# A change to a kernel

A Trainium2 kernel in raw Bass. Each change is traced through the code before it is run; then its result is given, and at the end why.

## The inputs

From the reference program:

~~~python
kernel_name = 'mk_metaformer_d4_conv_nchw256_r4_7f9c5d'
~~~

The reference program's inputs, by name, type and shape:

~~~text
x: float32 [2, 64, 64, 64]
L0_conv_Wa: float32 [64, 64]
L0_conv_ba: float32 [64]
L0_conv_Wb: float32 [64, 64]
L0_conv_bb: float32 [64]
L0_conv_Wg: float32 [64, 64]
L0_conv_bg: float32 [64]
L0_conv_Wo: float32 [64, 64]
L0_conv_bo: float32 [64]
L0_ffn_router_w: float32 [8, 64]
L0_ffn_w1: float32 [8, 64, 64]
L0_ffn_b1: float32 [8, 64]
L0_ffn_w2: float32 [8, 64, 64]
L0_ffn_b2: float32 [8, 64]
L1_conv_w: float32 [8, 72, 8]
L1_conv_b: float32 [64]
L1_ffn_W_gat: float32 [64, 16]
L1_ffn_att_src: float32 [4, 4]
L1_ffn_att_dst: float32 [4, 4]
L1_ffn_b_gat: float32 [16]
L1_ffn_ln_gamma: float32 [16]
L1_ffn_ln_beta: float32 [16]
L1_ffn_W1: float32 [4, 64, 128]
L1_ffn_b1: float32 [4, 128]
L1_ffn_W2: float32 [4, 128, 64]
L1_ffn_b2: float32 [4, 64]
L1_ffn_edge_index: int32 [2, 262144]
L2_conv_qkv_w: float32 [192, 64]
L2_conv_qkv_b: float32 [192]
L2_conv_dwc_w: float32 [64, 1, 5, 5]
L2_conv_dwc_b: float32 [64]
L2_conv_norm_w: float32 [64]
L2_conv_proj_w: float32 [64, 64]
L2_conv_proj_b: float32 [64]
L2_ffn_Wg: float32 [64, 8]
L2_ffn_bg: float32 [8]
L2_ffn_W1: float32 [8, 64, 256]
L2_ffn_b1: float32 [8, 256]
L2_ffn_W2: float32 [8, 256, 64]
L2_ffn_b2: float32 [8, 64]
L3_conv_dw_weight: float32 [64, 1, 7, 7]
L3_conv_dk_w1: float32 [16, 64]
L3_conv_dk_b1: float32 [16]
L3_conv_dk_w2: float32 [196, 16]
L3_conv_dk_b2: float32 [196]
L3_conv_cg_w1: float32 [16, 64]
L3_conv_cg_b1: float32 [16]
L3_conv_cg_w2: float32 [64, 16]
L3_conv_cg_b2: float32 [64]
L3_ffn_router_w: float32 [8, 64]
L3_ffn_w1: float32 [8, 64, 64]
L3_ffn_b1: float32 [8, 64]
L3_ffn_w2: float32 [8, 64, 64]
L3_ffn_b2: float32 [8, 64]
~~~

## The kernel

This version passes the check below. Parts that the changes do not touch are left out, as marked.

~~~python
from contextlib import ExitStack
import concourse.bass as bass
from concourse import mybir
F32 = mybir.dt.float32
I32 = mybir.dt.int32
BF16 = mybir.dt.bfloat16
ALU = mybir.AluOpType
ACT = mybir.ActivationFunctionType
AX = mybir.AxisListType.X
P = 128
B, C, IMG = 2, 64, 64
TOK = B * IMG * IMG
NT = TOK // P
TPB = NT // B
# ... lines 15 to 23 left out
HEADS, GE = 4, 4
TAPS = 32
ROW = HEADS * GE + HEADS
ACC = ROW + HEADS
# ... lines 28 to 30 left out
def program(nc, d, out, scratch, stages):
    with ExitStack() as ctx:
        def sb(name, shape, dt=F32, c=ctx):
            return c.enter_context(nc.sbuf_tensor(name, shape, dt))
        def sem(name):
            return ctx.enter_context(nc.semaphore(name))
# ... lines 37 to 44 left out
        gates = sb("gates", [P, NT, 8])
# ... lines 46 to 58 left out
        W = {}
# ... lines 60 to 62 left out
        def wt(stage, name, shape, dt=F32):
            n = 1
            for s in shape[1:]:
# ... lines 66 to 71 left out
            ap = wmem[r][0:shape[0], at:at + words]
            if dt is not F32:
                ap = ap.bitcast(dt)
            if len(shape) == 3:
                ap = ap.rearrange("p (a b) -> p a b", b=shape[2])
            if len(shape) == 4:
                ap = ap.rearrange("p (a b c) -> p a b c", b=shape[2], c=shape[3])
# ... lines 79 to 83 left out
        def bcast_row(ap, n=P):
            return ap.rearrange("(o n) -> o n", o=1).broadcast_to([n, ap.shape[0]])
# ... lines 86 to 92 left out
        for s in range(8):
# ... lines 94 to 104 left out
            if s in FFN:
# ... lines 106 to 120 left out
                if s == 3:
                    load(s, wt(s, "w_gat", [P, 32]), d["L1_ffn_W_gat"])
                    for n in ("att_src", "att_dst", "b_gat", "ln_gamma", "ln_beta"):
# ... lines 124 to 184 left out
        has = spare(NT)
        start_f = spare(NT)
        start_i = spare(NT, I32)
        end_i = spare(NT, I32)
        part_i = spare(NT, I32)
        part_f = spare(NT)
        cont = spare(NT)
# ... lines 192 to 213 left out
        with region() as r:
            hid = sb("hid", [P, RING, 2, 512], F32, r)
            gate_parts = sb("gate_parts", [P, TPB, 2, 32], BF16, r)
# ... lines 217 to 236 left out
        with region() as r:
            src_i = sb("src_i", [P, EPP + 2 * WIN], I32, r)
            same = pos_all[:, :].bitcast(F32)
            a_dst_e = sb("a_dst_e", [P, EPP, HEADS], F32, r)
            idx_ring = sb("idx_ring", [P, 2, WIN], I32, r)
            rows = sb("rows", [P, 2, WIN, ROW], F32, r)
            h_tok = sb("h_tok", [P, NT, ROW], F32, r)
            a_dst = sb("a_dst", [P, NT, HEADS], F32, r)
            first_i = sb("first_i", [P, 1], I32, r)
            first_f = sb("first_f", [P, 1], F32, r)
            last_dst = sb("last_dst", [P, 2], F32, r)
            prev_dst = sb("prev_dst", [P, 2], F32, r)
            join = sb("join", [P, 2], F32, r)
            last = sb("last", [P, 3, ROW], F32, r)
            last_t = sb("last_t", [ROW, 8, P + 1], F32, r)
            carry = sb("carry", [P, ACC], F32, r)
            carry_b = sb("carry_b", [P, 3, ACC], BF16, r)
            spec_row = sb("spec_row", [P, ROW], F32, r)
            e_spec = sb("e_spec", [P, NT, HEADS], F32, r)
            spec_off = sb("spec_off", [P, NT], F32, r)
            with region() as q:
                dst_i = sb("dst_i", [P, EPP], I32, q)
                dst_f = sb("dst_f", [P, EPP], F32, q)
                sorted_e = packed
            with region() as q:
                z = packed[:, HEADS * GE * WIN:HEADS * GE * WIN + WIN * HEADS].bitcast(F32).rearrange("p (w h) -> p w h", w=WIN)
                e4 = sb("e4", [P, HEADS, WIN], F32, q)
                restart = sb("restart", [P, WIN], F32, q)
                runmax = sb("runmax", [P, 2, HEADS, WIN + 1], F32, q)
                expo = sb("expo", [P, 2, HEADS, WIN], F32, q)
                scale = sb("scale", [P, 2, 2, HEADS, WIN], F32, q)
                msg = packed[:, 0:HEADS * GE * WIN].bitcast(F32).rearrange("p (h e w) -> p h e w", h=HEADS, e=GE)
                sums = sb("sums", [P, 2, WIN, ACC], F32, q)
        with region() as r:
            sb("below_tok_end", [P, EPP + 2 * WIN], F32, r)
# ... lines 272 to 277 stand in the diff
            tmp = sb("tmp", [P, NT, ROW], F32, r)
            sc1 = sb("sc1", [P, NT], F32, r)
            sc2 = sb("sc2", [P, NT], F32, r)
        sems = {}
        def S(name):
            if name not in sems:
                sems[name] = sem(name)
# ... lines 285 to 290 stand in the diff
        last_stage = max(stages)
        def steps(st, name):
            if name in ("centred", "squared", "var", "std", "rstd", "rstd_back", "chan"):
                return 8
            if name == "y_ready":
                return 8 if st in FFN else 0
            if name == "x_sum":
                return 8 if st in (1, 7) else 0
            if name in ("img_low", "img_up"):
                return 8 if st in (2, 4, 6) else 0
            if name == "conv":
                return 16 if st in (2, 4, 6) else 0
            if name == "conv_add":
                return CONV_ADDS if st in (2, 4, 6) else 0
            if name in ("conv_below", "img_zero"):
                return int(st in (2, 4, 6))
            if st not in FFN:
                return 0
            if name in ("up", "hid"):
                return 16 * FFN[st][0] * FFN[st][1] // P
            if name == "down":
                return 8 * FFN[st][0] * FFN[st][1] // P
            if name in ("gate_rows", "gate_rows_t"):
                return 8
            if name in ("spread", "scaled"):
                return 16 * min(FFN[st][0] * FFN[st][1] // P, FFN[st][0])
            if name == "router":
                return 2 * int(st != 3)
            if name in ("gate_parts", "gate_in", "gate_exp"):
                return 2
            return int(name in ("ffn_spread", "parts_clear"))
        def at(st, name):
            return sum(steps(e, name) for e in stages if e < st)
# ... lines 324 to 327 left out
        def group(n):
            return slice(n * 512, (n + 1) * 512)
# ... lines 330 to 364 left out
        def ln_root(a, st, n):
# ... lines 366 to 368 left out
            nc.scalar.activation(r, ln_bank(st, n)[:, 0:P], ACT.Sqrt, bias=eps[:, e:e + 1]).then_inc(S("std"), 1)
        def ln_recip(v, st, n):
            v.wait_ge(S("std"), at(st, "std") + n + 1)
            v.reciprocal(rstd[:, n % 2, :], rstd[:, n % 2, :]).then_inc(S("rstd"), 1)
# ... lines 373 to 412 left out
        def ffn_tensor(pe, st):
# ... lines 414 to 419 left out
            def up(i):
# ... lines 421 to 425 left out
                for b in range(2):
                    h = slice(b * C, (b + 1) * C)
# ... lines 428 to 436 left out
            def spread(s):
# ... lines 438 to 442 left out
                for b in range(2):
                    r = slice(32 * b, 32 * b + 3 * E)
# ... lines 445 to 447 left out
            def down(i):
                n, k = divmod(i, NH)
                if k == 0:
                    if n >= 1:
                        pe.wait_ge(S("y_ready"), at(st, "y_ready") + n)
                    for j in range(3):
                        for b in range(2):
                            r = slice(32 * b, 32 * b + 3 * E)
# ... lines 456 to 491 left out
        def ffn_scalar(a, st):
            E, HD, _ = FFN[st]
            NH = E * HD // P
            def gate_exp(h):
                m = gs[1][:, h * TPB:(h + 1) * TPB]
                a.wait_ge(S("gate_in"), at(st, "gate_in") + h + 1)
                nc.scalar.activation(m, m, ACT.Exp).then_inc(S("gate_exp"), 1)
# ... lines 499 to 528 left out
        def gate_vector(v, link, st):
            E = FFN[st][0]
            n = TPB * E
            order = (order8 if E == 8 else order4)[:, :].unsqueeze(1).broadcast_to([P, TPB, E])
            def part(g, h):
                return g[:, h * n:(h + 1) * n].rearrange("p (t e) -> p t e", e=E)
            def each(g, h):
                return gs[g][:, h * TPB:(h + 1) * TPB]
            def bc(m):
                return m.unsqueeze(2).broadcast_to([P, TPB, E])
            def largest(h):
# ... lines 540 to 542 left out
                else:
                    v.wait_ge(S("router"), at(st, "router") + h + 1)
                    values = bank[4 + h][:, 0:n].rearrange("p (t e) -> p t e", e=E)
                    if st == 5:
                        link(v.tensor_tensor(d, values, W[st, "bg"].unsqueeze(1).broadcast_to([P, TPB, E]), ALU.add))
                        values = d
                link(v.tensor_reduce(each(0, h), values, AX, ALU.max))
                link(v.tensor_tensor(d, values, bc(each(0, h)), ALU.subtract))
                link(v.scalar_tensor_tensor(eq, d, 0.0, order, ALU.is_ge, ALU.mult))
                link(v.tensor_reduce(each(2, h), eq, AX, ALU.max))
                link(v.tensor_tensor(one, eq, bc(each(2, h)), ALU.is_equal))
                link(v.scalar_tensor_tensor(rest, one, 2 * NEG, d, ALU.mult, ALU.add))
                link(v.tensor_reduce(each(0, h), rest, AX, ALU.max))
                link(v.tensor_copy(each(1, h), each(0, h)))
                v.sem_inc(S("gate_in"), 1)
            def second(h):
# ... lines 559 to 561 left out
                link(v.tensor_reduce(each(2, h), eq, AX, ALU.max))
                link(v.tensor_tensor(two, eq, bc(each(2, h)), ALU.is_equal))
            def shares(h):
# ... lines 565 to 567 left out
                link(v.reciprocal(each(3, h), each(3, h)))
# ... lines 569 to 572 left out
                parts = gate_parts[:, h * TPB // 2:(h + 1) * TPB // 2, :, :].rearrange("p t b e -> p (t b) e")
                for i in range(3):
                    link(v.tensor_copy(parts[:, :, i * E:(i + 1) * E], G))
                    if i < 2:
                        link(v.tensor_tensor(G, G, parts[:, :, i * E:(i + 1) * E], ALU.subtract))
# ... lines 578 to 584 left out
        def ffn_spread(v, link, st):
# ... lines 586 to 592 left out
            link(v.tensor_copy(W[st, "spread"].rearrange("p (e w) -> p e w", w=w), expert_of.unsqueeze(2).broadcast_to([C, E, w])))
            for i in range(3):
                link(v.tensor_copy(b2_parts[:, i, :], b2))
                if i < 2:
                    link(v.tensor_tensor(b2, b2, b2_parts[:, i, :], ALU.subtract))
            link(v.memset(gate_parts[:, :, :, 3 * E:32], 0.0))
            v.sem_inc(S("ffn_spread"), 1)
        def ffn_vector(v, link, st, meanwhile=None):
# ... lines 601 to 613 left out
            for s in range(8 * NS + 8 // KS + 1):
# ... lines 615 to 622 left out
                if s < 8 * NS:
                    for b in range(2):
# ... lines 625 to 627 left out
                        v.tensor_tensor(blocks, blocks, bank[4 + b][:, :].unsqueeze(1).broadcast_to([P, KS, 512]), ALU.mult).then_inc(S("scaled"), 1)
                if behind(2) is not None:
                    ready(behind(2))
                if st != 7:
                    if behind(6) is not None:
                        ln_recip(v, st + 1, behind(6))
                    if behind(8) is not None:
                        n = behind(8)
                        ln_scale(v, st + 1, n)
                        if st == 5:
                            v.wait_ge(S("chan"), at(6, "chan") + n + 1)
                            v.tensor_reduce(pool8[:, n:n + 1], n_pair[:, group(n)], AX, ALU.add).then_inc(S("s6_pool8"), 1)
# ... lines 640 to 731 left out
        def conv_vector(v, link, st, between=None, after=None):
# ... lines 733 to 854 left out
        def l0_vector(v, link):
            v.wait_ge(*weights_in(0))
            x = x_pair[:, :].rearrange("p (h w) -> p h w", w=IMG)
            link(v.tensor_tensor(x, x, W[0, "bo"].unsqueeze(1).broadcast_to([P, IMG, IMG]), ALU.add))
# ... lines 859 to 862 left out
            for b in range(B):
                for g in range(8 * b, 8 * b + 8):
# ... lines 865 to 868 left out
                    v.tensor_tensor(b_h[:, c0:c0 + 8, :], bank[g % 2][C:P, :].rearrange("p (i l) -> p i l", l=C),
                                    W[0, "bb"][C:P].unsqueeze(1).broadcast_to([C, 8, C]), ALU.add).then_inc(S("s0_b"), 1)
# ... lines 871 to 884 left out
        def l2_tensor(pe):
            pe.wait_ge(*weights_in(4))
            for n in range(8):
                pe.wait_ge(S("chan"), at(4, "chan") + n + 1)
                for g in (2 * n, 2 * n + 1):
                    if g >= 2:
                        pe.wait_ge(S("s4_qkv"), g - 1)
                    for t in range(2):
                        for b in range(B):
                            r = slice(b * C, (b + 1) * C)
# ... lines 895 to 899 left out
                for b in range(B):
                    r = slice(b * C, (b + 1) * C)
                    m = nc.tensor.matmul(bank[4 + n % 2][r, :], W[4, "qkv"][r, 2 * C:], n_pair[r, group(n)], start=True, stop=True)
                m.then_inc(S("s4_v_t"), 1)
            def between(g):
                if g >= 8:
# ... lines 906 to 909 left out
                    for t in range(4):
                        T = 2 * (4 * n + t)
                        m = nc.tensor.transpose(bank[4 + n % 2][:, t * P:(t + 1) * P], sq_tok[:, T:T + 2, :].rearrange("p b c -> p (b c)"), ident[:, :])
                    m.then_inc(S("s4_q_t"), 1)
                if g == 12:
                    pe.wait_ge(S("s4_k"), 2)
                    for b in range(B):
                        for t in range(TPB):
                            m = nc.tensor.matmul(bank[6][b * C:(b + 1) * C, 0:C + 1], k_tok[:, 2 * t + b, :], v_tok[:, 2 * t + b, :], start=(t == 0), stop=(t == TPB - 1))
# ... lines 919 to 924 left out
            def att(n):
# ... lines 926 to 928 left out
                for t in range(4):
                    for b in range(B):
                        r = slice(b * C, (b + 1) * C)
# ... lines 932 to 941 left out
            def proj(n):
# ... lines 943 to 945 left out
                for b in range(B):
                    r = slice(b * C, (b + 1) * C)
# ... lines 948 to 959 left out
        def feature(j):
            kind, h = FEATURES[j]
            part = slice(h * TPB, (h + 1) * TPB)
            return kind, h, (k_tok if kind == "k" else q_tok)[:, part, :], sq_tok[:, part, :], ssq[:, int(kind == "q"), part]
        def features_scalar(a, i):
# ... lines 965 to 972 left out
            if 3 <= i < 7:
                kind, b, _, _, w = feature(i - 3)
                a.wait_ge(S(f"s4_{kind}_ssq"), b + 1)
                nc.scalar.activation(w, w, ACT.Sqrt).then_inc(S(f"s4_{kind}_norm"), 1)
        def features_vector(v, link, g):
            if 1 <= g < 5:
                kind, b, _, u, w = feature(g - 1)
                v.wait_ge(S(f"s4_{kind}_sq"), b + 1)
                link(v.tensor_reduce(w, u, AX, ALU.add))
                v.sem_inc(S(f"s4_{kind}_ssq"), 1)
            if 4 <= g < 8:
# ... lines 984 to 986 left out
                link(v.reciprocal(w, w))
                link(v.tensor_tensor(t if kind == "k" else u, t, w.unsqueeze(2).broadcast_to([P, TPB, C]), ALU.mult))
                v.sem_inc(S(f"s4_{kind}"), 1)
        def l2_scalar(a):
# ... lines 991 to 1002 left out
            for k in range(15):
                if k < 8:
                    T = slice(8 * k, 8 * k + 8)
                    a.wait_ge(S("s4_att"), k + 1)
                    nc.scalar.activation(q_tok[:, T, :], k_tok[:, T, :], ACT.Square).then_inc(S("s4_att_sq"), 1)
                if 0 <= k - 1 < 8:
                    w = ssq[:, 1, 8 * (k - 1):8 * k]
                    a.wait_ge(S("s4_att_ms"), k)
                    nc.scalar.activation(w, w, ACT.Sqrt).then_inc(S("s4_att_rms"), 1)
# ... lines 1012 to 1016 left out
        def l2_vector(v, link):
            v.wait_ge(*weights_in(4))
            link(v.memset(qkv_tok[:, :, 3 * C:], 1.0))
            link(v.tensor_tensor(W[4, "conv"], W[4, "proj"].unsqueeze(1).broadcast_to([P, 18, C]),
                                 W[4, "dwc"].unsqueeze(2).broadcast_to([P, 18, C]), ALU.mult))
            v.sem_inc(S("s4_conv_w"), 1)
            bias = W[4, "qkv_b"].unsqueeze(1).unsqueeze(1).broadcast_to([P, 2, 2, 3 * C])
# ... lines 1024 to 1043 left out
            def evacuate(n):
# ... lines 1045 to 1049 left out
                link(v.reciprocal(w, w))
                v.tensor_tensor(dst, src[:, :, :, 0:C], w.unsqueeze(3).broadcast_to([P, 4, 2, C]), ALU.mult).then_inc(S("s4_att"), 1)
            def mean_square(n):
                w = ssq[:, 1, 8 * n:8 * n + 8]
                v.wait_ge(S("s4_att_sq"), n + 1)
                link(v.tensor_reduce(w, q_tok[:, 8 * n:8 * n + 8, :], AX, ALU.add))
                v.tensor_scalar(w, w, 1.0 / C, 1e-5, ALU.mult, ALU.add).then_inc(S("s4_att_ms"), 1)
            def normed(n):
# ... lines 1058 to 1060 left out
                link(v.reciprocal(w, w))
                v.tensor_tensor(att_flat[:, n % 2, :].rearrange("p (t c) -> p t c", c=C), t, w.unsqueeze(2).broadcast_to([P, 8, C]), ALU.mult).then_inc(S("s4_att_done"), 1)
# ... lines 1063 to 1078 left out
        def l3_tensor(pe):
            pe.wait_ge(*weights_in(6))
            pe.wait_ge(S("s6_pool"), 1)
            for i, w in enumerate(("dk_w1", "cg_w1")):
                for b in range(B):
                    r = slice(b * C, (b + 1) * C)
# ... lines 1085 to 1109 left out
        def l3_vector(v, link):
            v.wait_ge(S("s6_pool8"), 8)
            link(v.tensor_reduce(pooled[:, :], pool8[:, :], AX, ALU.add))
# ... lines 1113 to 1115 left out
            link(v.tensor_copy(hid_rep[:, :, :], hid16[:, 0, :].unsqueeze(2).broadcast_to([16, B, P])))
# ... lines 1117 to 1120 left out
            for h in range(2):
                p = slice(h * C, (h + 1) * C)
# ... lines 1123 to 1131 left out
            for b in range(B):
                some = fused[:, b, :].rearrange("p (x n) -> p x n", x=4)[:, 0:3, 0:6]
                link(v.tensor_tensor(diag[:, b, :, :].rearrange("p (x n) c -> p x n c", x=4)[:, 0:3, 0:6, :],
                                     ident2[:, :].unsqueeze(1).unsqueeze(1).broadcast_to([P, 3, 6, C]),
                                     some.unsqueeze(3).broadcast_to([P, 3, 6, C]), ALU.mult))
# ... lines 1137 to 1142 left out
            for b in range(B):
                p = slice(b * C, (b + 1) * C)
# ... lines 1145 to 1158 left out
        def split_position(v, step, pos, part, tmp, tmp_i):
            quot, rest, off = tmp
# ... lines 1161 to 1165 left out
            step(v.tensor_tensor(part, part, off, ALU.subtract))
# ... lines 1167 to 1176 left out
        def graph_tensor(pe):
            for t in range(TPB):
# ... lines 1179 to 1183 left out
            nc.tensor.transpose(bank[3][0:NT, 0:P], part_f[:, :], ident[:, :]).then_inc(S("s3_lists_t"), 1)
            for q in range(16):
                pe.wait_ge(S("s3_list_rows"), 1)
                if q >= 4:
                    pe.wait_ge(S("s3_list_of"), q - 3)
                nc.tensor.matmul(bank[4 + q % 4][:, :], ones_b[0:NT, :], list_rows[:, q * 512:(q + 1) * 512], start=True, stop=True).then_inc(S("s3_list_t"), 1)
            pe.wait_ge(S("s3_last"), 1)
            for i in range(3):
                m = nc.tensor.transpose(bank[2][0:ROW, i * P:(i + 1) * P], last[:, i, :], ident[:, :])
            m.then_inc(S("s3_last_t"), 1)
            pe.wait_ge(S("s3_across"), 1)
            nc.tensor.transpose(bank[3][:, 0:ROW], last_t[0:ROW, 4, 1:P + 1], ident[0:ROW, 0:ROW])
            nc.tensor.transpose(bank[3][:, 32:32 + ROW], last_t[0:ROW, 0, 1:P + 1], ident[0:ROW, 0:ROW]).then_inc(S("s3_carry_t"), 1)
            pe.wait_ge(S("s3_list_of"), 16)
            pe.wait_ge(S("s3_carry"), 1)
            for q in range(4):
                for T in range(16 * q, 16 * q + 16):
                    for i in range(3):
                        m = nc.tensor.matmul(bank[4 + q][:, T % 16 * ACC:(T % 16 + 1) * ACC], list_of[:, T * P:(T + 1) * P], carry_b[:, i, :], start=(i == 0), stop=(i == 2))
                m.then_inc(S("s3_carried_t"), 1)
        def graph_scalar(a):
            def window(i, b):
                a.wait_ge(S("s3_expo"), 2 * i + b + 1)
                nc.scalar.activation(scale[:, b, :, :, :], expo[:, :, :, :], ACT.Exp).then_inc(S("s3_scale"), 1)
            pairs = pairs_in_use(a)
            with a.Fori(0, NW // 2) as i:
                with a.If(i < pairs):
                    for b in range(2):
                        window(i, b)
            a.wait_ge(S("s3_across_in"), 1)
            nc.scalar.activation(last_t[0:ROW, 2, 1:P + 1], last_t[0:ROW, 1, 1:P + 1], ACT.Exp).then_inc(S("s3_across_exp"), 1)
            nc.scalar.activation(last_t[0:ROW, 3, 1:P + 1], last_t[0:ROW, 5, 1:P + 1], ACT.Exp).then_inc(S("s3_across_exp"), 1)
# ... lines 1216 to 1225 stand in the diff
            v.wait_ge(S("col_iota"), 1)
            link(v.memset(src_i[:, EPP:EPP + 2 * WIN], 0))
            link(v.tensor_scalar(src_i[:, 0:EPP], sorted_e, TOK - 1, None, ALU.bitwise_and))
            link(v.tensor_scalar(dst_i[:, :], sorted_e, 13, None, ALU.logical_shift_right))
            link(v.tensor_scalar(dst_f[:, :], dst_i[:, :], -float(KEY_BASE), None, ALU.add))
            link(v.scalar_tensor_tensor(same[:, :], dst_f[:, :], float(TOK), dst_f[:, :], ALU.is_lt, ALU.mult))
            link(v.scalar_tensor_tensor(same[:, :], col_iota, span[:, 0:1], same[:, :], ALU.is_lt, ALU.mult))
            link(v.tensor_reduce(last_dst[:, 0:1], same[:, :], AX, ALU.max))
            link(v.tensor_copy(last_dst[:, 1:2], last_dst[:, 0:1]))
            v.sem_inc(S("s3_last_dst"), 1)
            link(v.tensor_tensor(same[:, 1:EPP], dst_f[:, 1:EPP], dst_f[:, 0:EPP - 1], ALU.is_equal))
            link(v.tensor_scalar(first_f[:, :], dst_f[:, 0:1], float(TOK - 1), None, ALU.min))
            link(v.tensor_copy(first_i[:, :], first_f[:, :]))
            link(v.tensor_tensor(join[:, 1:2], dst_f[:, 0:1], last_dst[:, 0:1], ALU.is_equal))
            link(v.memset(same[:, 0:1], 0.0))
            v.sem_inc(S("s3_idx_all"), 1)
            for b in range(2):
                link(v.tensor_copy(idx_ring[:, b, :], src_i[:, b * WIN:(b + 1) * WIN]))
                v.sem_inc(S("s3_idx"), 1)
        def places_vector(v, link):
            v.wait_ge(S("starts_t"), 1)
            link(v.tensor_copy(starts, bank[5][:, 256:256 + NB]))
            link(v.tensor_copy(total, bank[5][:, 256 + NB:257 + NB]))
            link(v.tensor_tensor(counted, ends[:, 1:NB + 1], starts, ALU.subtract))
            link(v.tensor_copy(seg_base[:, :], starts[:, 0:NT]))
            link(v.tensor_copy(seg_size[:, :], counted[:, 0:NT]))
            link(v.tensor_copy(spec_n, counted[:, NT:NB]))
            link(v.tensor_scalar(limits, list_w, float(2 * WIN * P), None, ALU.mult))
            link(v.memset(limits[:, 0:1], -1.0))
            link(v.tensor_scalar(limits, limits, total, None, ALU.is_lt))
            link(v.tensor_reduce(span[:, 1:2], limits, AX, ALU.add))
# ... lines 1257 to 1263 left out
            link(v.reciprocal(span[:, 1:2], span[:, 0:1]))
            link(v.tensor_scalar(span[:, 2:3], span[:, 0:1], -1.0, None, ALU.mult))
            link(v.tensor_scalar(span[:, 3:4], span[:, 0:1], -1.0, float(EPP), ALU.mult, ALU.add))
            link(v.tensor_scalar(has[:, :], seg_size[:, :], 0.0, None, ALU.is_gt))
            link(v.tensor_scalar(start_f[:, :], has[:, :], -1.0, -1.0e9, ALU.add, ALU.mult))
# ... lines 1269 to 1276 left out
            link(v.tensor_copy(end_i[:, :], start_f[:, :]))
            link(v.tensor_scalar(cont[:, :], part_f[:, :], span[:, 0:1], None, ALU.mult))
            link(v.tensor_tensor(cont[:, :], seg_base[:, :], cont[:, :], ALU.is_lt))
            link(v.tensor_tensor(cont[:, :], cont[:, :], has[:, :], ALU.mult))
# ... lines 1281 to 1288 left out
        def graph_vector(v, link):
            H16 = HEADS * GE
            def rep(ap, n):
                return ap.unsqueeze(1).broadcast_to([P, NT, n])
            v.wait_ge(*weights_in(3))
            v.wait_ge(S("s3_h_t"), 1)
            for i in range(2):
                link(v.tensor_copy(h_tok[:, :, 0:H16].rearrange("p (b t) f -> p t b f", b=B)[:, 16 * i:16 * i + 16, :, :],
                                   bank[i][:, :].rearrange("p (t b f) -> p t b f", b=B, f=H16)))
            prod16 = a_dst_e[:, 0:NT * GE, :].rearrange("p (t g) h -> p t (g h)", g=GE)
            for att, dst in (("att_src", h_tok[:, :, H16:ROW]), ("att_dst", a_dst[:, :, :])):
                link(v.tensor_tensor(prod16, h_tok[:, :, 0:H16], rep(W[3, att], H16), ALU.mult))
                link(v.tensor_reduce(dst, prod16.rearrange("p t (h g) -> p t h g", g=GE), AX, ALU.add))
            v.sem_inc(S("s3_tok"), 1)
            v.wait_ge(S("s3_lists_t"), 1)
            link(v.tensor_tensor(list_rows.rearrange("t (u p) -> t u p", p=P), bank[3][0:NT, 0:P].unsqueeze(1).broadcast_to([NT, NT, P]),
                                 ident[0:NT, 0:NT].unsqueeze(2).broadcast_to([NT, NT, P]), ALU.mult))
# ... lines 1306 to 1312 left out
            for h in range(HEADS):
# ... lines 1314 to 1317 left out
            def window(i, b, first=False):
# ... lines 1319 to 1327 left out
                step(v.tensor_tensor(z[:, :, :], rows[:, b, :, H16:ROW], a_dst_e[:, at, :], ALU.add))
# ... lines 1329 to 1332 left out
                for h in range(HEADS):
                    step(v.tensor_tensor_scan(runmax[:, b, h, 1:WIN + 1], restart[:, :], e4[:, h, :], runmax[:, prev, h, WIN:WIN + 1], ALU.add, ALU.max))
                step(v.tensor_tensor(expo[:, 0, :, :], runmax[:, b, :, 0:WIN], restart[:, :].unsqueeze(1).broadcast_to([P, HEADS, WIN]), ALU.add))
                step(v.tensor_tensor(expo[:, 0, :, :], expo[:, 0, :, :], runmax[:, b, :, 1:WIN + 1], ALU.subtract))
                step(v.tensor_tensor(expo[:, 1, :, :], e4[:, :, :], runmax[:, b, :, 1:WIN + 1], ALU.subtract))
                v.sem_inc(S("s3_expo"), 1)
                v.wait_ge(S("s3_scale"), g + 1)
                step(v.tensor_tensor(msg[:, :, :, :], rows[:, b, :, 0:H16].rearrange("p c (h t) -> p h t c", t=GE),
                                     scale[:, b, 1, :, :].unsqueeze(2).broadcast_to([P, HEADS, GE, WIN]), ALU.mult))
                if not first:
                    v.wait_ge(s_yout[b], i * 16)
                for f in range(ROW):
                    h = f // GE if f < H16 else f - H16
                    val = msg[:, h, f % GE, :] if f < H16 else scale[:, b, 1, h, :]
                    step(v.tensor_tensor_scan(sums[:, b, :, f], scale[:, b, 0, h, :], val, sums[:, prev, WIN - 1, f:f + 1], ALU.mult, ALU.add))
                step(v.tensor_copy(sums[:, b, :, ROW:ACC].rearrange("p c h -> p h c"), runmax[:, b, :, 1:WIN + 1]))
# ... lines 1349 to 1360 left out
            link(v.tensor_copy(last[:, 0, :], end[:, 0:ROW]))
            link(v.tensor_copy(last[:, 1, 0:H16].rearrange("p (h t) -> p h t", t=GE), end[:, ROW:ACC].unsqueeze(2).broadcast_to([P, HEADS, GE])))
            link(v.tensor_copy(last[:, 1, H16:ROW], end[:, ROW:ACC]))
            link(v.tensor_tensor(join[:, 0:1], join[:, 0:1], join[:, 1:2], ALU.mult))
            link(v.tensor_scalar(join[:, 0:1], join[:, 0:1], -1.0, -NEG, ALU.add, ALU.mult))
            link(v.tensor_copy(last[:, 2, :], join[:, 0:1].broadcast_to([P, ROW])))
            v.sem_inc(S("s3_last"), 1)
            v.wait_ge(S("s3_last_t"), 1)
            R = last_t[0:ROW, :, :]
            src = bank[2][0:ROW, :]
            one = slice(1, P + 1)
            link(v.tensor_copy(R[:, 6, one], src[:, 2 * P:3 * P]))
            link(v.tensor_copy(R[:, 7, one], src[:, P:2 * P]))
            link(v.memset(R[:, 0, 0:1], NEG))
            link(v.tensor_tensor_scan(R[:, 0, one], R[:, 6, one], R[:, 7, one], NEG, ALU.add, ALU.max))
            link(v.tensor_tensor(R[:, 1, one], R[:, 0, 0:P], R[:, 6, one], ALU.add))
            link(v.tensor_tensor(R[:, 1, one], R[:, 1, one], R[:, 0, one], ALU.subtract))
            link(v.tensor_tensor(R[:, 5, one], R[:, 7, one], R[:, 0, one], ALU.subtract))
            v.sem_inc(S("s3_across_in"), 1)
            v.wait_ge(S("s3_across_exp"), 2)
            link(v.tensor_tensor(R[:, 3, one], R[:, 3, one], src[:, 0:P], ALU.mult))
            link(v.tensor_tensor_scan(R[:, 4, one], R[:, 2, one], R[:, 3, one], 0.0, ALU.mult, ALU.add))
            v.sem_inc(S("s3_across"), 1)
            v.wait_ge(S("s3_carry_t"), 1)
            link(v.tensor_copy(carry[:, 0:ROW], bank[3][:, 0:ROW]))
            link(v.tensor_copy(carry[:, ROW:ACC], bank[3][:, 32 + H16:32 + ROW]))
            for i in range(3):
                link(v.tensor_copy(carry_b[:, i, :], carry[:, :]))
                if i < 2:
                    link(v.tensor_tensor(carry[:, :], carry[:, :], carry_b[:, i, :], ALU.subtract))
            v.sem_inc(S("s3_carry"), 1)
            link(v.tensor_tensor(e_self[:, :, :], h_tok[:, :, H16:ROW], a_dst[:, :, :], ALU.add))
            link(v.scalar_tensor_tensor(e_self[:, :, :], e_self[:, :, :], 0.2, e_self[:, :, :], ALU.mult, ALU.max))
            link(v.tensor_scalar(has[:, :], has[:, :], -1.0, -NEG, ALU.add, ALU.mult))
            link(v.tensor_scalar(cont[:, :], cont[:, :], -1.0, -NEG, ALU.add, ALU.mult))
            v.wait_ge(S("s3_spec"), 16)
            link(v.tensor_tensor(e_spec[:, :, :], a_dst[:, :, :], rep(spec_row[:, H16:ROW], HEADS), ALU.add))
# ... lines 1398 to 1455 stand in the diff
            pairs = pairs_in_use(sp)
            sp.wait_ge(S("s3_last_dst"), 1)
            sp.dma_start(prev_dst[1:P, :], last_dst[0:P - 1, :]).then_inc(S("s3_prev_dst"), 16)
            rows_v = row_d.rearrange("(t p) f -> p t f", p=P)
            sp.wait_ge(S("s3_tok"), 1)
            sp.dma_start(rows_v, h_tok[:, :, :]).then_inc(S("s3_tables"), 16)
            sp.dma_start(adst_d.rearrange("(t p) f -> p t f", p=P), a_dst[:, :, :]).then_inc(S("s3_tables"), 16)
            sp.wait_ge(S("s3_tables"), 32)
            sp.dma_start(spec_row[:, :], row_d[TOK - 1:TOK, :].broadcast_to([P, ROW])).then_inc(S("s3_spec"), 16)
            sp.wait_ge(S("s3_starts"), 16 * NT)
            sp.dma_start(a_dst_e[:, :, :].rearrange("p j h -> p (j h)"), start_d.rearrange("(p j) h -> p (j h)", p=P)).then_inc(S("s3_starts_in"), 16)
            out_v = sums_d.rearrange("(p j) f -> p j f", p=P)
            with sp.Fori(0, NW // 2) as i:
                with sp.If(i < pairs):
                    for b in range(2):
                        sp.wait_ge(S("s3_sums"), 2 * i + b + 1)
                        sp.dma_start(out_v[:, bass.ds((2 * i + b) * WIN, WIN), :], sums[:, b, :, :]).then_inc(s_yout[b], 16)
        def graph_pool(g):
            def at(ap):
                return bass.IndirectOffsetOnAxis(ap=ap, axis=0)
            g.wait_ge(S("places"), 1)
            g.wait_ge(S("s3_tok"), 1)
            for T in range(NT):
                g.indirect_dma_start(out=start_d[:, :], out_offset=at(start_i[:, T:T + 1]), in_=a_dst[:, T, :], in_offset=None,
                                     bounds_check=EDGES - 1, oob_is_err=False).then_inc(S("s3_starts"), 16)
            g.wait_ge(S("s3_tables"), 32)
            g.wait_ge(S("s3_idx_all"), 1)
            for b in range(2):
                g.wait_ge(S("s3_idx"), b + 1)
                g.sem_inc(S("s3_pool_go"), 1)
                for c in range(WIN):
                    g.indirect_dma_start(out=rows[:, b, c, :], out_offset=None, in_=row_d[:, :], in_offset=at(idx_ring[:, b, c:c + 1])).then_inc(s_gath[b], 16)
            g.wait_ge(S("s3_starts_in"), 16)
            g.indirect_dma_start(out=a_dst_e[:, 0, :], out_offset=None, in_=adst_d[:, :], in_offset=at(first_i[:, 0:1])).then_inc(S("s3_adst"), 16)
            pairs = pairs_in_use(g)
            with g.Fori(1, NW // 2) as i:
                with g.If(i < pairs):
                    for b in range(2):
                        g.wait_ge(S("s3_idx"), 2 * i + b + 1)
                        g.sem_inc(S("s3_pool_go"), 1)
                        for c in range(WIN):
                            g.indirect_dma_start(out=rows[:, b, c, :], out_offset=None, in_=row_d[:, :], in_offset=at(idx_ring[:, b, c:c + 1])).then_inc(s_gath[b], 16)
            for b in range(2):
# ... lines 1499 to 1505 stand in the diff
            return ADDRESS[bit] if bit < 11 else bit - 11
        def lanes(buf, fixed):
            names, sizes, index, free, shown = [], {}, [slice(None)], 0, []
            for bit in range(10, -2, -1):
                if bit in fixed or bit < 0:
                    if free:
                        shown.append((f"f{bit + 1}", 1 << free))
                        free = 0
                    if bit >= 0:
                        shown.append((f"b{bit}", 2))
                else:
                    free += 1
            for name, n in shown:
                names.append(name)
                sizes[name] = n
                index.append(fixed[int(name[1:])] if name[0] == "b" else slice(None))
            ap = buf.rearrange(f"p ({' '.join(names)}) -> p {' '.join(names)}", **sizes)
            return ap[tuple(index)]
        def sort_steps():
            for k in range(1, KEY_BITS + 1):
                if k > 11:
                    yield "turn", k, None, None
                    for h in range(2):
                        for bit in range(k - 1, 10, -1):
                            yield "step", k, bit, h
                        yield "half", k, None, h
                    yield "turn", k, None, None
                    for h in range(2):
                        for bit in (10, 9, 8):
                            yield "step", k, bit, h
                    rest, halves = (range(7, 1, -1), (1, 0)) if k < KEY_BITS else (range(7, 0, -1), (0,))
# ... lines 1537 to 1548 left out
        BLANKS = EPP * ACC // (NT * C)
# ... lines 1550 to 1556 left out
        def sort_sync(sp):
# ... lines 1558 to 1562 left out
            sums_v = sums_d.rearrange("e f -> (e f)").rearrange("(i p n) -> i p n", i=BLANKS, p=C)
# ... lines 1564 to 1567 left out
        def sort_pool(g):
# ... lines 1569 to 1580 left out
            for h in range(2):
                p = slice(h * C, (h + 1) * C)
# ... lines 1583 to 1589 left out
            g.tensor_tensor(centre[:, :], ident[:, :], centre[:, :], ALU.subtract).then_inc(S("c_ready"), 1)
# ... lines 1591 to 1594 left out
            for h in range(2):
                p = slice(h * C, (h + 1) * C)
# ... lines 1597 to 1603 left out
            def at(ap):
                return bass.IndirectOffsetOnAxis(ap=ap, axis=0)
# ... lines 1606 to 1608 left out
            for n in range(NB):
                g.indirect_dma_start(out=blocks[:, n, :], out_offset=None, in_=sorted_d[:, :], in_offset=at(found_i[:, n:n + 1])).then_inc(S("block_in"), 16)
# ... lines 1611 to 1614 left out
            for w in range(8):
                g.indirect_dma_start(out=sorted_e[:, 8 * WIN * w:8 * WIN * (w + 1)].bitcast(F32), out_offset=None, in_=runs, in_offset=at(list_i[:, w:w + 1])).then_inc(S("list_in"), 16)
            g.wait_ge(*done(2))
            g.iota(col_iota, pattern=[[1, EPP]], base=0, channel_multiplier=0, allow_small_or_imprecise_dtypes=True).then_inc(S("col_iota"), 1)
        def sort_tensor(pe):
            n = 0
            at = 0
            for kind, k, bit, h in sort_steps():
                if kind == "half":
                    pe.wait_ge(S("sort_half"), n + 1)
                    for c in range(8):
                        col = slice(h * HALF + c * P, h * HALF + (c + 1) * P)
# ... lines 1627 to 1661 left out
        def sort_vector(v, link):
# ... lines 1663 to 1676 left out
            link(v.tensor_copy(spread_out[:, :, :].rearrange("p t (b c) -> p t b c", b=2),
                               ident[:, :].rearrange("p (t s) -> p t s", t=4)[:, :, 0:2].unsqueeze(3).broadcast_to([P, 4, 2, C])))
# ... lines 1679 to 1684 left out
            for kind, k, bit, h in sort_steps():
                if kind == "step" and k == 8 and bit == 7:
                    v.wait_ge(S("std"), 8)
                    v.reciprocal(rstd0[:, :, :], rstd0[:, :, :]).then_inc(S("rstd"), 8)
# ... lines 1689 to 1756 left out
            for c in range(8):
                v.tensor_scalar(below[:, c, :], iota_d[:, :], first_b[:, c:c + 1], None, ALU.is_gt).then_inc(S("below"), 1)
                if c == 0:
                    v.wait_ge(S("sub_shifted"), 1)
                    link(v.tensor_tensor(sub_step[:, :, :], sub_tab[:, :, :], bank[7][:, 0:P].rearrange("p (i n) -> p i n", i=2), ALU.subtract))
                    v.sem_inc(S("sub_step"), 1)
            for c in range(8):
                part = slice(16 * c, 16 * c + 16)
                subs = psum[:, (2 * c) % 6 * 512:(2 * c) % 6 * 512 + 1024].rearrange("p (t n) -> p t n", n=64)
                v.wait_ge(S("below_t"), c + 1)
                link(v.tensor_tensor(sub_lt[:, :, :], subs[:, :, 1:64], bound_d[:, part].unsqueeze(2).broadcast_to([P, 16, 63]), ALU.is_lt))
                link(v.tensor_reduce(counted[:, part], sub_lt[:, :, :], AX, ALU.add))
# ... lines 1769 to 1774 left out
        def count_before(v, link):
            rows_k = keys[:, :, :].rearrange("p a (n s) -> p (a n) s", s=SUBS)
            b = bound.bitcast(F32).unsqueeze(2).broadcast_to([P, NB, SUBS])
            link(v.tensor_tensor(rows_k, rows_k, b, ALU.is_lt))
            link(v.tensor_reduce(counted, rows_k, AX, ALU.add))
# ... lines 1780 to 1786 left out
        def _(sp):
# ... lines 1788 to 1806 left out
            for n in range(8):
                part = slice(n * 512, (n + 1) * 512)
# ... lines 1809 to 1856 left out
            def link(ins):
                chain[0] += 1
                ins.then_inc(S("vector_chain"), 1)
                v.wait_ge(S("vector_chain"), chain[0])
# ... lines 1861 to 1876 left out
def layouts(inputs):
# ... lines 1878 to 1882 left out
    for n in ("L0_ffn", "L1_ffn", "L2_ffn", "L3_ffn"):
# ... lines 1884 to 1887 left out
        d[n + "_b1"] = c(b1.reshape(-1, P).T)
        E = b2.shape[0]
# ... lines 1890 to 1896 left out
    def twice(w):
        out = np.zeros((2, w.shape[0], 2, w.shape[1]), w.dtype)
        for b in range(2):
            out[b, :, b] = w
        return out.reshape(2 * w.shape[0], -1)
    for n in ("L0_ffn", "L3_ffn"):
        d[n + "_router"] = twice(d.pop(n + "_router_w").T)
# ... lines 1904 to 1907 left out
    def kernel_pairs(taps):
        k = taps.shape[0]
        pairs = (k + 1) // 2
        both = np.zeros((2, taps.shape[2], pairs, pairs, 2) + taps.shape[3:], taps.dtype)
# ... lines 1912 to 1914 left out
        return both.reshape((2 * taps.shape[2], pairs * pairs, -1))
# ... lines 1916 to 1921 left out
    d["L2_qkv_wT"] = c(d.pop("L2_conv_qkv_w").T)
    d["L2_proj_wT"] = c(d.pop("L2_conv_proj_w").T)
    d["L2_dwc_taps"] = kernel_pairs(d.pop("L2_conv_dwc_w")[:, 0].transpose(1, 2, 0)).reshape(P, -1)
    d["L3_dw_taps"] = kernel_pairs(d.pop("L3_conv_dw_weight")[:, 0].transpose(1, 2, 0)).reshape(P, -1)
    d["L3_dk_w1T"] = c(d.pop("L3_conv_dk_w1").T)
    d["L3_cg_w1T"] = c(d.pop("L3_conv_cg_w1").T)
    d["L3_cg_w2T"] = c(d.pop("L3_conv_cg_w2").T)
    def dyn_pairs(a):
        a = a.reshape(4, 7, 7, -1)
        both = np.zeros((4, 2, 4, 4, 2, a.shape[-1]), a.dtype)
# ... lines 1932 to 1934 left out
        return c(both.reshape(8 * TAPS, -1).T)
# ... lines 1936 to 1939 left out
def kernel(**inputs):
# ... lines 1941 to 1945 left out
    d = {n[3:]: nc.dram_tensor(n, a.shape, mybir.dt.from_np(a.dtype), kind="ExternalInput").ap() for n, a in arrays.items()}
    out = nc.dram_tensor("out", (B, C, IMG, IMG), F32, kind="ExternalOutput").ap()
    scratch = {n: nc.dram_tensor("scratch_" + n, s, F32, kind="Internal").ap() for n, s in (
        ("start", (EDGES, HEADS)), ("row", (TOK, ROW)), ("adst", (TOK, HEADS)),
        ("sums", (EDGES, ACC)))}
# ... lines 1951 to 1954 left out
~~~

## The check

Each version is built for the chip and then run in the instruction-level simulator with its race detector on. The run must end, and the outputs must be finite and agree with the reference within bounds. A version can fail by a data race, a semaphore race, a deadlock, NaN or inf, wrong values, a read of memory that it has not written, or a refusal by the build. The simulator fills memory that was never written with NaN and refuses most reads of bytes that still belong to an earlier tile.

## Change 1, to the kernel above

~~~diff
--- before.py
+++ after.py
@@ -272,6 +272,7 @@
             tok_end = sb("tok_end", [P, NT, ACC], F32, r)
             tok_carry = sb("tok_carry", [P, NT, ACC], F32, r)
             m_all = sb("m_all", [P, NT, HEADS], F32, r)
+            m_rest = sb("m_rest", [P, NT, HEADS], F32, r)
             e_self = sb("e_self", [P, NT, HEADS], F32, r)
             wgt = sb("wgt", [P, 4, NT, HEADS], F32, r)
             agg = sb("agg", [P, NT, ROW], F32, r)
@@ -285,6 +286,7 @@
             return sems[name]
         s_gath = [sem("s_gathered0"), sem("s_gathered1")]
         s_yout = [sem("s_sums_out0"), sem("s_sums_out1")]
+        s_end = [sem("s_end_rows0"), sem("s_end_rows1")]
         sorted_d, start_d, row_d, adst_d, sums_d = (scratch[n] for n in ("sorted", "start", "row", "adst", "sums"))
         MIXERS = (0, 2, 4, 6)
         CONV_ADDS = 33
@@ -1216,10 +1218,14 @@
             for q in range(4):
                 a.wait_ge(S("s3_carried_t"), q + 1)
                 nc.scalar.copy(tok_carry[:, 16 * q:16 * q + 16, :], bank[4 + q][:, 0:16 * ACC].rearrange("p (t f) -> p t f", f=ACC)).then_inc(S("s3_tok_carry"), 1)
-            a.wait_ge(S("s3_merge_in"), 1)
-            nc.scalar.activation(wgt[:, :, :, :], wgt[:, :, :, :], ACT.Exp).then_inc(S("s3_merge_exp"), 1)
-            a.wait_ge(S("s3_score_var"), 1)
-            nc.scalar.activation(sc2[:, :], sc2[:, :], ACT.Sqrt).then_inc(S("s3_score_std"), 1)
+            a.wait_ge(S("s3_rest_in"), 1)
+            nc.scalar.activation(wgt[:, 1:4, :, :], wgt[:, 1:4, :, :], ACT.Exp).then_inc(S("s3_rest_exp"), 1)
+            for u in range(2):
+                T = slice(u * TPB, (u + 1) * TPB)
+                a.wait_ge(S("s3_merge_in"), u + 1)
+                nc.scalar.activation(wgt[:, 0:2, T, :], wgt[:, 0:2, T, :], ACT.Exp).then_inc(S("s3_merge_exp"), 1)
+                a.wait_ge(S("s3_score_var"), u + 1)
+                nc.scalar.activation(sc2[:, T], sc2[:, T], ACT.Sqrt).then_inc(S("s3_score_std"), 1)
         def lists_vector(v, link):
             link(v.memset(prev_dst[:, :], -1.0))
             v.wait_ge(S("list_in"), 16 * 8)
@@ -1398,58 +1404,68 @@
             link(v.scalar_tensor_tensor(e_spec[:, :, :], e_spec[:, :, :], 0.2, e_spec[:, :, :], ALU.mult, ALU.max))
             link(v.tensor_scalar(spec_off[:, :], spec_n, 0.0, None, ALU.is_gt))
             link(v.tensor_scalar(spec_off[:, :], spec_off[:, :], -1.0, -NEG, ALU.add, ALU.mult))
-            v.wait_ge(S("s3_tok_end"), 16 * NT)
             v.wait_ge(S("s3_tok_carry"), 4)
             def bc4(ap):
-                return ap.unsqueeze(2).broadcast_to([P, NT, HEADS])
-            link(v.tensor_tensor(wgt[:, 0, :, :], tok_end[:, :, ROW:ACC], bc4(has[:, :]), ALU.add))
-            link(v.tensor_tensor(wgt[:, 1, :, :], tok_carry[:, :, ROW:ACC], bc4(cont[:, :]), ALU.add))
-            link(v.tensor_tensor(m_all[:, :, :], wgt[:, 0, :, :], wgt[:, 1, :, :], ALU.max))
-            link(v.tensor_tensor(m_all[:, :, :], m_all[:, :, :], e_self[:, :, :], ALU.max))
-            link(v.tensor_tensor(wgt[:, 3, :, :], e_spec[:, :, :], bc4(spec_off[:, :]), ALU.add))
-            link(v.tensor_tensor(m_all[:, :, :], m_all[:, :, :], wgt[:, 3, :, :], ALU.max))
-            link(v.tensor_tensor(wgt[:, 3, :, :], wgt[:, 3, :, :], m_all[:, :, :], ALU.subtract))
-            link(v.tensor_tensor(wgt[:, 0, :, :], wgt[:, 0, :, :], m_all[:, :, :], ALU.subtract))
-            link(v.tensor_tensor(wgt[:, 1, :, :], wgt[:, 1, :, :], m_all[:, :, :], ALU.subtract))
-            link(v.tensor_tensor(wgt[:, 2, :, :], e_self[:, :, :], m_all[:, :, :], ALU.subtract))
-            v.sem_inc(S("s3_merge_in"), 1)
-            v.wait_ge(S("s3_merge_exp"), 1)
+                return ap.unsqueeze(2).broadcast_to([P, ap.shape[1], HEADS])
             def weigh(out, src, w, ones_too=True):
+                n = w.shape[1]
                 link(v.tensor_tensor(out[:, :, 0:H16].rearrange("p t (h g) -> p t h g", g=GE), src[:, :, 0:H16].rearrange("p t (h g) -> p t h g", g=GE),
-                                     w.unsqueeze(3).broadcast_to([P, NT, HEADS, GE]), ALU.mult))
+                                     w.unsqueeze(3).broadcast_to([P, n, HEADS, GE]), ALU.mult))
                 if ones_too:
                     link(v.tensor_tensor(out[:, :, H16:ROW], src[:, :, H16:ROW], w, ALU.mult))
                 else:
                     link(v.tensor_copy(out[:, :, H16:ROW], w))
-            weigh(agg, tok_end, wgt[:, 0, :, :])
-            weigh(tmp, tok_carry, wgt[:, 1, :, :])
-            link(v.tensor_tensor(agg[:, :, :], agg[:, :, :], tmp[:, :, :], ALU.add))
+            link(v.tensor_tensor(wgt[:, 1, :, :], tok_carry[:, :, ROW:ACC], bc4(cont[:, :]), ALU.add))
+            link(v.tensor_tensor(m_rest[:, :, :], wgt[:, 1, :, :], e_self[:, :, :], ALU.max))
+            link(v.tensor_tensor(wgt[:, 3, :, :], e_spec[:, :, :], bc4(spec_off[:, :]), ALU.add))
+            link(v.tensor_tensor(m_rest[:, :, :], m_rest[:, :, :], wgt[:, 3, :, :], ALU.max))
+            link(v.tensor_tensor(wgt[:, 1, :, :], wgt[:, 1, :, :], m_rest[:, :, :], ALU.subtract))
+            link(v.tensor_tensor(wgt[:, 2, :, :], e_self[:, :, :], m_rest[:, :, :], ALU.subtract))
+            link(v.tensor_tensor(wgt[:, 3, :, :], wgt[:, 3, :, :], m_rest[:, :, :], ALU.subtract))
+            v.sem_inc(S("s3_rest_in"), 1)
+            v.wait_ge(S("s3_rest_exp"), 1)
+            weigh(agg, tok_carry, wgt[:, 1, :, :])
             weigh(tmp, h_tok, wgt[:, 2, :, :], False)
             link(v.tensor_tensor(agg[:, :, :], agg[:, :, :], tmp[:, :, :], ALU.add))
             link(v.tensor_tensor(wgt[:, 3, :, :], wgt[:, 3, :, :], bc4(spec_n), ALU.mult))
             weigh(tmp, rep(spec_row[:, :], ROW), wgt[:, 3, :, :], False)
             link(v.tensor_tensor(agg[:, :, :], agg[:, :, :], tmp[:, :, :], ALU.add))
-            den = agg[:, :, H16:ROW]
-            link(v.tensor_scalar(den, den, 1e-16, None, ALU.add))
-            link(v.reciprocal(den, den))
-            A = agg[:, :, 0:H16]
-            A4 = A.rearrange("p t (h g) -> p t h g", g=GE)
-            link(v.tensor_tensor(A4, A4, den.unsqueeze(3).broadcast_to([P, NT, HEADS, GE]), ALU.mult))
-            link(v.tensor_tensor(A, A, rep(W[3, "b_gat"], H16), ALU.add))
-            link(v.tensor_reduce(sc1[:, :], A, AX, ALU.add))
-            link(v.tensor_scalar(sc1[:, :], sc1[:, :], 1.0 / H16, None, ALU.mult))
-            link(v.tensor_tensor(A, A, sc1[:, :].unsqueeze(2).broadcast_to([P, NT, H16]), ALU.subtract))
-            T16 = tmp[:, :, 0:H16]
-            link(v.tensor_tensor(T16, A, A, ALU.mult))
-            link(v.tensor_reduce(sc2[:, :], T16, AX, ALU.add))
-            link(v.tensor_scalar(sc2[:, :], sc2[:, :], 1.0 / H16, 1e-5, ALU.mult, ALU.add))
-            v.sem_inc(S("s3_score_var"), 1)
-            v.wait_ge(S("s3_score_std"), 1)
-            link(v.reciprocal(sc2[:, :], sc2[:, :]))
-            link(v.tensor_tensor(A, A, sc2[:, :].unsqueeze(2).broadcast_to([P, NT, H16]), ALU.mult))
-            link(v.tensor_tensor(A, A, rep(W[3, "ln_gamma"], H16), ALU.mult))
-            link(v.tensor_tensor(A, A, rep(W[3, "ln_beta"], H16), ALU.add))
-            link(v.tensor_reduce(gates[:, :, 4:8], A.rearrange("p t (h g) -> p t g h", g=GE), AX, ALU.add))
+            for u in range(2):
+                T = slice(u * TPB, (u + 1) * TPB)
+                n = TPB
+                def per(ap, m):
+                    return ap.unsqueeze(1).broadcast_to([P, n, m])
+                v.wait_ge(s_end[u], 16 * TPB)
+                link(v.tensor_tensor(wgt[:, 0, T, :], tok_end[:, T, ROW:ACC], bc4(has[:, T]), ALU.add))
+                link(v.tensor_tensor(m_all[:, T, :], wgt[:, 0, T, :], m_rest[:, T, :], ALU.max))
+                link(v.tensor_tensor(wgt[:, 0, T, :], wgt[:, 0, T, :], m_all[:, T, :], ALU.subtract))
+                link(v.tensor_tensor(wgt[:, 1, T, :], m_rest[:, T, :], m_all[:, T, :], ALU.subtract))
+                v.sem_inc(S("s3_merge_in"), 1)
+                v.wait_ge(S("s3_merge_exp"), u + 1)
+                weigh(tmp[:, T, :], tok_end[:, T, :], wgt[:, 0, T, :])
+                weigh(agg[:, T, :], agg[:, T, :], wgt[:, 1, T, :])
+                link(v.tensor_tensor(agg[:, T, :], agg[:, T, :], tmp[:, T, :], ALU.add))
+                den = agg[:, T, H16:ROW]
+                link(v.tensor_scalar(den, den, 1e-16, None, ALU.add))
+                link(v.reciprocal(den, den))
+                A = agg[:, T, 0:H16]
+                A4 = A.rearrange("p t (h g) -> p t h g", g=GE)
+                link(v.tensor_tensor(A4, A4, den.unsqueeze(3).broadcast_to([P, n, HEADS, GE]), ALU.mult))
+                link(v.tensor_tensor(A, A, per(W[3, "b_gat"], H16), ALU.add))
+                link(v.tensor_reduce(sc1[:, T], A, AX, ALU.add))
+                link(v.tensor_scalar(sc1[:, T], sc1[:, T], 1.0 / H16, None, ALU.mult))
+                link(v.tensor_tensor(A, A, sc1[:, T].unsqueeze(2).broadcast_to([P, n, H16]), ALU.subtract))
+                T16 = tmp[:, T, 0:H16]
+                link(v.tensor_tensor(T16, A, A, ALU.mult))
+                link(v.tensor_reduce(sc2[:, T], T16, AX, ALU.add))
+                link(v.tensor_scalar(sc2[:, T], sc2[:, T], 1.0 / H16, 1e-5, ALU.mult, ALU.add))
+                v.sem_inc(S("s3_score_var"), 1)
+                v.wait_ge(S("s3_score_std"), u + 1)
+                link(v.reciprocal(sc2[:, T], sc2[:, T]))
+                link(v.tensor_tensor(A, A, sc2[:, T].unsqueeze(2).broadcast_to([P, n, H16]), ALU.mult))
+                link(v.tensor_tensor(A, A, per(W[3, "ln_gamma"], H16), ALU.mult))
+                link(v.tensor_tensor(A, A, per(W[3, "ln_beta"], H16), ALU.add))
+                link(v.tensor_reduce(gates[:, T, 4:8], A.rearrange("p t (h g) -> p t g h", g=GE), AX, ALU.add))
             val = gt[0][:, 0:NT * 4].rearrange("p (t b e) -> p t b e", b=B, e=4)
             link(v.tensor_scalar(val, gates[:, :, 4:8].rearrange("p (b t) e -> p t b e", b=B), 1.0 / HEADS, None, ALU.mult))
         def graph_sync(sp):
@@ -1499,7 +1515,7 @@
                 g.wait_ge(s_yout[b], pairs * 16)
                 g.sem_inc(S("s3_pool_go"), 1)
             for T in range(NT):
-                g.indirect_dma_start(out=tok_end[:, T, :], out_offset=None, in_=sums_d[:, :], in_offset=at(end_i[:, T:T + 1])).then_inc(S("s3_tok_end"), 16)
+                g.indirect_dma_start(out=tok_end[:, T, :], out_offset=None, in_=sums_d[:, :], in_offset=at(end_i[:, T:T + 1])).then_inc(s_end[T // TPB], 16)
         HALF = EPP // 2
         ADDRESS = {**{i: i for i in range(7)}, 8: 7, 9: 8, 10: 9, 7: 10}
         def address(bit):
~~~

### Trace

1. The diff, hunk by hunk.
 - Last region: new tile `m_rest`, [P, NT, HEADS] F32, placed after `m_all`.
 - Semaphores: list `s_end`, two entries, created eagerly.
 - `graph_scalar`: one Exp over `wgt` becomes an Exp over `wgt[:, 1:4]`, then for two halves an Exp over `wgt[:, 0:2, T, :]` and a Sqrt over `sc2[:, T]`. New names are `s3_rest_in` and `s3_rest_exp`; `s3_merge_*` and `s3_score_*` now count to 2.
 - `graph_vector`: the `s3_tok_end` wait is removed. Carry, self and spec parts are merged first into `agg` with `m_rest`, then each half of `tok_end` is added and normed.
 - `graph_pool`: the 64 gathers increment `s_end[T // TPB]`.

2. Sizes. TOK = 8192, NT = 64, TPB = 32, ROW = 20, ACC = 24, H16 = 16. `HALF = EPP // 2` is walked as eight blocks of P, so HALF is 1024 and EPP is 2048.

3. Does the new tile push the last region onto live tiles of the region it overlays? `below_tok_end` has the size of `src_i`, so `tok_end` starts where `a_dst_e` starts, assuming `region()` rewinds to one base. `a_dst_e` holds 2048 * 4 * 4 = 32768 bytes. The new contents are `tok_end` 6144, `tok_carry` 6144, `m_all` 1024, `m_rest` 1024, `e_self` 1024, `wgt` 4096, `agg` 5120, `tmp` 5120, `sc1` 256 and `sc2` 256, or 30208 bytes. That stays under 32768, so `idx_ring`, `rows`, `h_tok`, `a_dst` and `spec_row` are untouched. The overlay is no taller than the region beside it, so the peak does not grow either.

4. The removed wait on `s3_tok_end` also delayed the writes of `wgt`, `agg` and `tmp`. Could these now land on bytes still in use? They lie in `a_dst_e`. Its readers are Vector instructions, each through `link` or `step`, all earlier on this queue, as are the `e_self` write and `v.wait_ge(S("s3_tok_carry"), 4)`. Its DMA writers feed the windows; Pool waits `s3_starts_in` before the `first_i` gather, while the Vector waits for `s3_adst` sit in omitted lines. The DMAs in flight now are the `sums` outputs, which read `sums` and write DRAM, and the `tok_end` gathers, which write only `tok_end`. The early work writes neither tile.

5. Gather counting. T = 0 gives `s_end[0]`, T = 31 gives `s_end[0]`, T = 32 gives `s_end[1]`, and T = 63 gives `s_end[1]`. Each receives 32 * 16 = 512, and `v.wait_ge(s_end[u], 16 * TPB)` asks for 512. Could a gather of the second half fill the first count? It increments another semaphore, so no. The Trainium skill's DMA page says completion is not ordered between DMAs and only the full increment means landed; here each wait asks for every increment on its semaphore. Half-0 reads use columns 0:32 while gathers may still write 32:64, so the bytes are disjoint.

6. Scalar and Vector handshakes. Vector writes `wgt[:, 1]`, `[:, 2]` and `[:, 3]` through `link`, which waits for each completion, then does `v.sem_inc(S("s3_rest_in"), 1)`. Scalar waits 1, runs the Exp in place and increments `s3_rest_exp`; Vector waits 1. `wgt[:, 0]` is neither read nor written during this Exp.
 Trip u = 0: Vector writes `wgt[:, 0:2, 0:32]` and brings `s3_merge_in` to 1; Scalar's Exp brings `s3_merge_exp` to 1; Vector brings `s3_score_var` to 1; the Sqrt brings `s3_score_std` to 1.
 Trip u = 1: the same chain on 32:64 with every value at 2. Scalar cannot start it before Vector has passed the waits of trip 0. Each semaphore has one incrementing engine, and any trip-1 increment comes only after the trip-0 wait on that semaphore has passed, so no other increment meets a wait.

7. Is there a cycle? Scalar reaches `s3_rest_in` after its four `tok_carry` copies, and Vector waits for exactly those four first. The copies need TensorE's `s3_carried_t`, which needs `s3_carry`, sent earlier by Vector. Pool's gathers depend on `s_yout`, hence on window outputs, not on the merge. No printed wait leads back. A wait on `s3_tok_end` in an omitted line would hang; all printed uses are changed together.

8. Is `wgt[:, 1]` overwritten before use? Its first use is `weigh(agg, tok_carry, wgt[:, 1, :, :])`, linked before the half loop. `wgt[:, 3]` is scaled by `spec_n` after the Exp, and the later Exps cover only 0:2, so it is not exponentiated twice.

9. `bc4` now takes `ap.shape[1]` instead of NT. If `spec_n` were [P, 1], the result would be [P, 1, 4] against a [P, 64, 4] output. The source is `counted[:, NT:NB]`, and the counting loop fills `counted[:, part]` with 16 * c for c up to 7, or 128 columns. Thus NB = 128 and `spec_n` has 64 columns, which also matches `spec_off[:, :]` of [P, NT]. `has[:, T]` gives 32, and `cont` and `spec_off` give 64. The question closes on `counted[:, NT:NB]`.

10. Shapes in `weigh`: n is 64 for the full calls and 32 for the halves. `out[:, :, 0:H16]` on `agg[:, T, :]` is [P, 32, 16], split to [P, 32, 4, 4], and `w.unsqueeze(3)` broadcasts to the same. `per` gives [P, 32, 16]. The Exp operand is [P, 2, 32, 4], whose last two dims are contiguous. Everything is SBUF F32 starting at partition 0, legal for both engines. `weigh(agg, agg, ...)` in place writes each element where it was read, with w in another tile.

11. The arithmetic. After the first part, agg = carry*exp(c-m_rest) + self*exp(s-m_rest) + n*spec*exp(p-m_rest). With m_all = max(end, m_rest), `wgt[:, 0]` = exp(end-m_all) and `wgt[:, 1]` = exp(m_rest-m_all). The product exp(x-m_rest)*exp(m_rest-m_all) is the old weight. The denominator columns 16:20 are scaled too, since `ones_too` is true for `agg`, and 1e-16 is added only after the full sum, once per half. All exponents are at most 0, so nothing overflows; masked `has` or `cont` entries get NEG and exponentiate to zero as before.

12. First reads. `m_rest` is written whole by its first max. `agg` is written in 0:16 and 16:20 by the first `weigh`, and `tmp` likewise before use. `m_all[:, T]`, `sc1[:, T]` and `sc2[:, T]` are each written in the half before being read. `gates[:, T, 4:8]` is filled for 0:32 and 32:64 before `val` reads all 64. Half u holds batch u, matching `(b t)`.

13. Semaphore budget: `s3_tok_end` goes; two `s_end` and two `s3_rest_*` come, net plus three. The limit is 256 per core in the Trainium skill's overview. The total cannot be formed from the printed lines, so a small risk of refusal remains.

14. Weighing. No certain fault was found. The riskiest new access is the Vector read of `tok_end[:, 0:32]` while Pool's gathers still fill the second half; it is closed by `v.wait_ge(s_end[u], 16 * TPB)` on a semaphore that only that half's gathers raise. The residue is the semaphore total and omitted lines. The forecast is a pass.

Verdict before the run: it passes the check (chance of passing: 91 in 100).

### Result

The version passed the check.

## Why change 1 passed

A near version failed with a semaphore race:

~~~text
SemaphoreRace: DVE (I-11384) waits for semaphore $140 s3_tok_end >= 512, which can be met by Pool (I-1325) (incremented it to 16), Pool (I-1328) (incremented it to 32), Pool (I-1331) (incremented it to 48), Pool (I-1334) (incremented it to 64), Pool (I-1337) (incremented it to 80), Pool (I-1340) (incremented it to 96), Pool (I-1343) (incremented it to 112), Pool (I-1346) (incremented it to 128), Pool (I-1349) (incremented it to 144), Pool (I-1352) (incremented it to 160), Pool (I-1355) (incremented it to 176), Pool (I-1358) (incremented it to 192), Pool (I-1361) (incremented it to 208), Pool (I-1364) (incremented it to 224), Pool (I-1367) (incremented it to 240), Pool (I-1370) (incremented i [cut]
~~~

From that version to this one:

~~~diff
--- before.py
+++ after.py
@@ -287,4 +287,5 @@
         s_gath = [sem("s_gathered0"), sem("s_gathered1")]
         s_yout = [sem("s_sums_out0"), sem("s_sums_out1")]
+        s_end = [sem("s_end_rows0"), sem("s_end_rows1")]
         sorted_d, start_d, row_d, adst_d, sums_d = (scratch[n] for n in ("sorted", "start", "row", "adst", "sums"))
         MIXERS = (0, 2, 4, 6)
@@ -1435,5 +1436,5 @@
                 def per(ap, m):
                     return ap.unsqueeze(1).broadcast_to([P, n, m])
-                v.wait_ge(S("s3_tok_end"), 16 * TPB * (u + 1))
+                v.wait_ge(s_end[u], 16 * TPB)
                 link(v.tensor_tensor(wgt[:, 0, T, :], tok_end[:, T, ROW:ACC], bc4(has[:, T]), ALU.add))
                 link(v.tensor_tensor(m_all[:, T, :], wgt[:, 0, T, :], m_rest[:, T, :], ALU.max))
@@ -1515,5 +1516,5 @@
                 g.sem_inc(S("s3_pool_go"), 1)
             for T in range(NT):
-                g.indirect_dma_start(out=tok_end[:, T, :], out_offset=None, in_=sums_d[:, :], in_offset=at(end_i[:, T:T + 1])).then_inc(S("s3_tok_end"), 16)
+                g.indirect_dma_start(out=tok_end[:, T, :], out_offset=None, in_=sums_d[:, :], in_offset=at(end_i[:, T:T + 1])).then_inc(s_end[T // TPB], 16)
         HALF = EPP // 2
         ADDRESS = {**{i: i for i in range(7)}, 8: 7, 9: 8, 10: 9, 7: 10}
~~~

The riskiest point is the early read `tok_end[:, T, ROW:ACC]` for u = 0, issued while gathers for columns 32 to 63 may still be running. What keeps it right is `v.wait_ge(s_end[u], 16 * TPB)` together with `.then_inc(s_end[T // TPB], 16)`. Each semaphore receives 32 increments of 16, or 512, and the wait asks for all 512.

The near version waited for `s3_tok_end >= 512` while all 64 gathers raised that one semaphore to 1024. The message names this wait, DVE (I-11384), and says Pool increments can meet it; its list is cut, so increments from the second 32 gathers being among them is likely, not shown. The u = 1 wait, for 1024, would have asked for the full total.

The rule is in the message, a wait that different increments can meet, and in the DMA skill page: DMAs in flight are not ordered in completion, and early engine completions of a later one can fill the count. By that page the near version's fault could let stale rows through on the chip (not run). Before the change, `v.wait_ge(S("s3_tok_end"), 16 * NT)` asked for every increment, which protected the shared semaphore.

The trace in hindsight. The forecast was right. Step 5 decided it: 32 gathers per semaphore, 512 each, and each wait asking for all of them. Recounted: the last region from `tok_end` on totals 30208 bytes under 32768, and the semaphores grow by three. The pass settles in the simulator the doubts of steps 7 and 13: no left-out line waits for ever on `s3_tok_end`, and the build accepts the semaphore total. Step 3 assumed that `region()` rewinds to one base, and step 4 left the `s3_adst` wait to omitted lines; both rested on unprinted code. Step 11 took NEG as large enough without its value.

To carry over. When one wait for a whole batch of DMAs is split into waits for parts, check that each part's wait asks for every increment on its semaphore that is ordered neither after the wait nor after the increments it counts; a threshold partway up a shared one can be met by other DMAs of the batch.
